# A change to a kernel

A Trainium2 kernel in raw Bass for eight cores. Each change is traced through the code before it is run; then its result is given, and at the end why.

## The inputs

From the reference program:

~~~python
kernel_name = 'mk_early_fusion_d2_tok_img768_r4_0912c6'
~~~

The reference program's inputs, by name, type and shape, before any split over the cores:

~~~text
x: float32 [32, 3, 64, 64]
txt: float32 [32, 77, 192]
L0_tok_W: float32 [192, 768]
L0_tok_b: float32 [192]
L0_attn_qkv_weight: float32 [576, 192]
L0_attn_qkv_bias: float32 [576]
L0_attn_proj_weight: float32 [192, 192]
L0_attn_proj_bias: float32 [192]
L0_ffn_gate_w: float32 [8, 192]
L0_ffn_shared_gate: float32 [2, 768, 192]
L0_ffn_shared_up: float32 [2, 768, 192]
L0_ffn_shared_down: float32 [2, 192, 768]
L0_ffn_routed_gate: float32 [8, 768, 192]
L0_ffn_routed_up: float32 [8, 768, 192]
L0_ffn_routed_down: float32 [8, 192, 768]
L1_attn_W_in: float32 [192, 1548]
L1_attn_conv_w: float32 [4, 1548]
L1_attn_theta_raw: float32 [1, 1, 12, 64, 1]
L1_attn_w_int_raw: float32 [1, 1, 6, 2, 64, 1]
L1_attn_decay_slopes: float32 [12]
L1_attn_score_scale: float32 [12]
L1_attn_score_bias: float32 [12]
L1_attn_phase_scale: float32 [12]
L1_attn_gated_norm_weight: float32 [1536]
L1_attn_W_readout: float32 [12, 128, 384]
L1_attn_W_gate: float32 [192, 1536]
L1_attn_W_out: float32 [2304, 192]
L1_ffn_ln1_g: float32 [192]
L1_ffn_ln1_b: float32 [192]
L1_ffn_qkv_w: float32 [576, 192]
L1_ffn_proj_w: float32 [192, 192]
L1_ffn_proj_b: float32 [192]
L1_ffn_ln2_g: float32 [192]
L1_ffn_ln2_b: float32 [192]
L1_ffn_gate_w: float32 [8, 192]
L1_ffn_gate_b: float32 [8]
L1_ffn_w1: float32 [8, 768, 192]
L1_ffn_b1: float32 [8, 768]
L1_ffn_w2: float32 [8, 192, 768]
L1_ffn_b2: float32 [8, 192]
~~~

## The kernel

This version passes the check below. Parts that the changes do not touch are left out, as marked.

~~~python
from contextlib import ExitStack, contextmanager
import numpy as np
import concourse.bass as bass
from concourse import mybir
F32 = mybir.dt.float32
BF16 = mybir.dt.bfloat16
I32 = mybir.dt.int32
ALU = mybir.AluOpType
ACT = mybir.ActivationFunctionType
X = mybir.AxisListType.X
NCORES = 8
BALL, NP_, NTXT, D = 32, 16, 77, 192
B = BALL // NCORES
L = NP_ + NTXT
T = B * L
TP = 124
TPG = 3
SPG = 4
GT = TP * TPG
G = T // GT
NTILE = T // TP
D1 = D - 128
KP = 768
HEADS, HD = 12, 16
HID, NE = 768, 8
IC = HID // 128
assert GT == SPG * L and G * GT == T and G == 1
class Core:
    def __init__(self, nc, ctx):
        self.nc = nc
        self.cleared = []
        self.stored = nc.alloc_semaphore("stored")
        self.H = self.sb(ctx, "H", [TP, NTILE * D])
        self.x0 = self.sb(ctx, "x0", [128, T])
        self.x1 = self.sb(ctx, "x1", [128, T])
        self.gmax = self.sb(ctx, "gmax", [128, 2])
        self.wmax = self.sb(ctx, "wmax", [128, 2])
        self.ident = self.sb(ctx, "ident", [128, 128])
        self.ones_row = self.sb(ctx, "ones_row", [1, 128])
        self.eps5 = self.sb(ctx, "eps5", [128, 1])
        self.eps6 = self.sb(ctx, "eps6", [128, 1])
        self.eps10 = self.sb(ctx, "eps10", [128, 1])
        self.kbd = self.sb(ctx, "kbd", [128, HEADS // 4, SPG, 4, L])
        self.vo = self.sb(ctx, "vo", [L, SPG, HEADS, HD + 1])
        self.PS = ctx.enter_context(nc.psum_tensor("PS", [128, 8, 512], F32))
    def sb(self, ctx, name, shape, dt=F32):
        return ctx.enter_context(self.nc.sbuf_tensor(name, shape, dt))
    def keep_busy(self, pe, count, bank=7):
        unit = self.ident[:, :].bitcast(BF16)
        for _ in range(count):
            pe.matmul(self.PS[:, bank, 0:256], unit[:, 0:128], unit[:, :], start=True, stop=True)
    def sem(self, ctx, name):
        self.sems.append(self.nc.alloc_semaphore(name))
        return self.sems[-1]
    @contextmanager
    def phase(self, last=False):
        self.sems = []
        with ExitStack() as ctx:
            yield ctx
        if last:
            return
        for sem in self.sems:
            self.nc.gpsimd.sem_clear(sem)
        self.nc.extend_free_semaphores([sem.num for sem in self.cleared])
        self.cleared = self.sems
NTT = 22
TTP = BALL * NTXT // NTT
NPT = BALL * NP_ // 128
NST = NTT + NPT
def rows_of(first, count):
    at = first
    while at < first + count:
        n = min(first + count, (at // TP + 1) * TP) - at
        yield at - first, at % TP, at // TP, n
        at += n
def embed(k, a, loads, mw, aw):
    nc = k.nc
    KC = KP // 128
    with k.phase() as ctx:
        NE_ = BALL * NP_ + D
# ... lines 81 to 87 stand in the diff
        sd, rs, nb = (k.sb(ctx, "em_" + n, [128, NST + NTILE]) for n in ("sd", "rs", "nb"))
        xt = k.sb(ctx, "em_xt", [TP, NTILE, D])
        chunk_in = [k.sem(ctx, f"em_chunk_in{c}") for c in range(KC)]
        text_in = [k.sem(ctx, f"em_text_in{g}") for g in range(4)]
        weight_in = [k.sem(ctx, f"em_weight_in{c}") for c in range(2)]
        fixed_in = k.sem(ctx, "em_fixed_in")
        unit_in = k.sem(ctx, "em_unit_in")
        consts = k.sem(ctx, "em_consts")
        mm = k.sem(ctx, "em_mm")
        ev = k.sem(ctx, "em_ev")
        joined = k.sem(ctx, "em_joined")
        stats = k.sem(ctx, "em_stats")
        aggr = [k.sem(ctx, f"em_aggr{g}") for g in range(6)]
        sd_ready = [k.sem(ctx, f"em_sd_ready{g}") for g in range(6)]
        rs_set = [k.sem(ctx, f"em_rs_set{g}") for g in range(6)]
# ... lines 103 to 109 stand in the diff
        TEXT = (0, 1, 2, 3)
        IMAGE, OWN = 4, 5
# ... lines 112 to 130 stand in the diff
                    text(g)
                    pixels(2 * g)
                    pixels(2 * g + 1)
                sp.dma_start(bp[:, :], a["tok_b"]).then_inc(fixed_in, 16)
                text(TEXT[-1])
                sp.dma_start(k.ident[:, :], a["c_ident"]).then_inc(unit_in, 16)
                for q in range(B):
                    for row, p, t, n in rows_of(q * L + NP_, NTXT):
                        sp.dma_start(k.H[p:p + n, t * D:(t + 1) * D], a["txt"][q, row:row + n, :]).then_inc(joined, 16)
                for c in range(2):
                    sp.dma_start(*aw.loads[c]).then_inc(weight_in[c], 16)
                loads(sp)
# ... lines 143 to 149 stand in the diff
                po.memset(k.kbd[:, :, :, :, :], 0.0)
                for u in range(SPG):
                    po.memset(k.vo[:, u, :, HD:HD + 1], 1.0)
            @block.vector
            def _(v):
                v.memset(k.ones_row[:, :], 1.0).then_inc(consts, 1)
                v.memset(k.eps5[:, :], 1e-5).then_inc(consts, 1)
                v.memset(k.eps6[:, :], 1e-6).then_inc(consts, 1)
# ... lines 158 to 164 stand in the diff
                        v.wait_ge(text_in[g], 16)
                    if g == OWN:
# ... lines 167 to 173 stand in the diff
                    for x in range(lo, hi):
                        v.bn_aggr(mv[0:p, x, :], st[0:p, x, :]).then_inc(aggr[g], 1)
                def scale_of(g):
                    lo, hi, p = groups[g]
                    v.wait_ge(sd_ready[g], 1)
# ... lines 179 to 200 stand in the diff
                spread_of(0)
# ... lines 202 to 224 stand in the diff
                v.tensor_reduce(k.gmax[0:D1, 1:2], k.PS[0:D1, 5, 0:TTP + 128], X, ALU.max)
            @block.tensor
            def _(pe):
                pe.wait_ge(consts, 3)
                for c in range(KC):
                    pe.wait_ge(chunk_in[c], 16)
                    for m in range(NPT):
                        pe.matmul(k.PS[:, m, 0:D], xp[:, c, m * 128:(m + 1) * 128], wp[:, c, :], start=(c == 0), stop=False)
                pe.wait_ge(fixed_in, 16)
# ... lines 234 to 251 stand in the diff
                mw.load_small(act)
                def root(g):
                    lo, hi, p = groups[g]
                    act.wait_ge(aggr[g], hi - lo)
                    act.activation(sd[0:p, lo:hi], mv[0:p, lo:hi, 1], ACT.Sqrt, bias=k.eps5[0:p, :]).then_inc(sd_ready[g], 1)
                def sizes(g):
# ... lines 258 to 274 stand in the diff
                act.preload_act_table_set("natural_log_exp_and_others")
                act.wait_ge(x_turned, 1)
                act.activation(k.x0[:, :], k.PS[:, 6, 0:GT], ACT.Copy)
                act.activation(k.x1[0:D1, :], k.PS[0:D1, 7, 0:GT], ACT.Copy)
class Spread:
    def __init__(self, k, ctx, tag):
        self.st = k.sb(ctx, tag + "st", [TP, NTILE * 6])
        self.mv = k.sb(ctx, tag + "mv", [TP, NTILE * 2])
    def sums(self, v, src, t):
        return v.bn_stats(self.st[:, t * 6:(t + 1) * 6], src[:, t * D:(t + 1) * D])
    def aggregate(self, v, t):
        return v.bn_aggr(self.mv[:, t * 2:t * 2 + 2], self.st[:, t * 6:t * 6 + 6])
class Column:
    def __init__(self, k, ctx, tag, gain):
        self.gain = gain
        self.gb = k.sb(ctx, tag + "gb", [128, 4])
        self.gb_in = k.nc.alloc_semaphore(tag + "gb_in")
    def load(self, sp):
        for n, ap in enumerate(self.gain):
            sp.dma_start(self.gb[0:128, n:n + 1], ap[0:128, :]).then_inc(self.gb_in, 16)
            sp.dma_start(self.gb[0:D1, n + 2:n + 3], ap[128:D, :]).then_inc(self.gb_in, 16)
class Norm:
    def __init__(self, k, ctx, tag, src, xt, keep=None, gain=None, spread=None, column=None, again=False):
        self.k, self.src, self.xt, self.keep, self.gain = k, src, xt, keep, gain
        self.known = spread is not None
        self.spread = spread if self.known else Spread(k, ctx, tag)
        self.st, self.mv = self.spread.st, self.spread.mv
        self.sd = k.sb(ctx, tag + "sd", [TP, NTILE])
        self.rs = k.sb(ctx, tag + "rs", [TP, NTILE])
        self.column = column
        self.again = again
        self.gb = column.gb if column else k.sb(ctx, tag + "gb", [128, 4])
        self.stats = k.sem(ctx, tag + "stats")
        self.aggr = k.sem(ctx, tag + "aggr")
        self.sd_ready = k.sem(ctx, tag + "sd_ready")
        self.rs_ready = k.sem(ctx, tag + "rs_ready")
        self.xt_ready = k.sem(ctx, tag + "xt_ready")
        self.turned = k.sem(ctx, tag + "turned")
        self.gb_in = column.gb_in if column else k.sem(ctx, tag + "gb_in")
        self.x0_ready = k.sem(ctx, tag + "x0_ready")
        self.x1_ready = k.sem(ctx, tag + "x1_ready")
    def load(self, sp):
        if self.gain and not self.column:
            for n, ap in enumerate(self.gain):
                sp.dma_start(self.gb[0:128, n:n + 1], ap[0:128, :]).then_inc(self.gb_in, 16)
                sp.dma_start(self.gb[0:D1, n + 2:n + 3], ap[128:D, :]).then_inc(self.gb_in, 16)
    def vector(self, v, wait=None):
        mv, src = self.mv, self.src
        if not self.known:
            for t in range(NTILE):
                if wait is not None:
                    v.wait_ge(wait, t + 1)
                self.spread.sums(v, src, t).then_inc(self.stats, 1)
            for t in range(NTILE):
                v.wait_ge(self.stats, t + 1)
                self.spread.aggregate(v, t).then_inc(self.aggr, 1)
        v.wait_ge(self.sd_ready, 1)
        v.reciprocal(self.rs[:, :], self.sd[:, :]).then_inc(self.rs_ready, 1)
        v.wait_ge(self.rs_ready, 1)
        for t in range(NTILE):
            dst = self.xt[:, t, :] if self.keep is None else self.keep[:, t * D:(t + 1) * D]
            v.tensor_scalar(dst, src[:, t * D:(t + 1) * D], mv[:, t * 2:t * 2 + 1],
                            self.rs[:, t:t + 1], ALU.subtract, ALU.mult).then_inc(self.xt_ready, 1)
    def tensor(self, pe):
        k = self.k
        for j in range(NTILE):
            pe.wait_ge(self.xt_ready, j + 1)
            pe.transpose(k.PS[:, 0, j * TP:(j + 1) * TP], self.xt[:, j, 0:128], k.ident[0:TP, 0:TP])
            ins = pe.transpose(k.PS[0:D1, 1, j * TP:(j + 1) * TP], self.xt[:, j, 128:D], k.ident[0:TP, 0:TP])
        ins.then_inc(self.turned, 1)
        k.keep_busy(pe, 5)
        self.done(pe)
    def root(self, act):
        if not self.known:
            act.wait_ge(self.aggr, NTILE)
        var = self.mv[:, :].rearrange("p (t s) -> p t s", s=2)[:, :, 1]
        if self.again:
            act.activation(self.sd[:, :], var, ACT.Sqrt, scale=1.0 + 1e-5, bias=self.k.eps10[0:TP, :]).then_inc(self.sd_ready, 1)
            return
        act.activation(self.sd[:, :], var, ACT.Sqrt, bias=self.k.eps5[0:TP, :]).then_inc(self.sd_ready, 1)
    def rows_a(self, act):
# ... lines 356 to 358 left out
        act.wait_ge(self.turned, 1)
        if self.gain:
            act.activation(k.x0[:, :], k.PS[:, 0, 0:GT], ACT.Identity, scale=gb[:, 0:1], bias=gb[:, 1:2]).then_inc(self.x0_ready, 1)
        else:
            act.activation(k.x0[:, :], k.PS[:, 0, 0:GT], ACT.Copy).then_inc(self.x0_ready, 1)
    def rows_b(self, v):
# ... lines 365 to 367 left out
        v.wait_ge(self.turned, 1)
# ... lines 369 to 372 left out
    def done(self, e):
# ... lines 374 to 376 left out
    def __init__(self, k, ctx, tag, w, proj, home=None):
# ... lines 378 to 388 left out
def attention(k, tag, resid, aw, spread, smooth=False, sync_work=None, pool_work=None, twice=None, twice_column=None, setup=None):
# ... lines 390 to 394 left out
    EARLY = 2 * 128
    HALF = 64
    ROWS = (slice(0, HALF), slice(HALF, 128), slice(0, HALF))
    VA = HD + 1
    RING = 4
    with k.phase() as ctx:
# ... lines 401 to 414 left out
        if twice:
            rows = qT[0:TP, 0:2, :].rearrange("p a n -> p (a n)")[:, 0:NTILE * D].rearrange("p (t d) -> p t d", d=D)
            outer = Norm(k, ctx, tag + "no_", k.H, None, keep=resid, spread=spread)
            inner = Norm(k, ctx, tag + "ni_", k.H, rows, gain=twice, spread=spread, column=twice_column, again=True)
        names = ("smooth_ln", "smooth_sum", "smooth_exp", "smooth_cs", "smooth_inv", "smoothed", "x_smoothed",
                 "q_mm", "k_mm", "r_mm", "q_ev", "k_ev_a", "k_ev_v", "v_mm", "v_ev", "s_mm", "q_rest", "mx_ready",
                 "s_free", "p_ready", "p_turned", "pt_ready", "o_mm", "rz_ready", "o_ready", "o_turned", "ot_ready",
                 "y_mm", "y_added", "stats", "rows_set", "ones_set")
        s = {n: k.sem(ctx, tag + n) for n in names}
        SB, KB, RB, TB, TO, OB = (0, 1, 2), 3, 5, (4, 5), 3, (6, 7)
        def after(e, sem, count):
            if count > 0:
                e.wait_ge(s[sem], count)
        def ready(e):
            e.wait_ge(aw.w_in, 16 * (2 if smooth else 4))
        def keys_of(c):
            rows, bank = (ROWS[c], KB) if c < 2 else (slice(HALF, 128), RB)
            return k.PS[rows, bank, 0:GT].rearrange("p (s l) -> p s l", s=SPG)
        def share_of(c, j):
            rows = ROWS[c] if c < 2 else slice(HALF, 128)
# ... lines 435 to 441 left out
        with nc.Block() as block:
# ... lines 443 to 460 left out
            def _(v):
                if inner:
# ... lines 463 to 465 left out
                    inner.done(v)
                if smooth:
# ... lines 468 to 485 left out
                    for part in (slice(0, EARLY), slice(EARLY, WC)):
                        for c, (ww, n) in enumerate(((w0, 128), (w1, D1))):
                            v.tensor_scalar(ww[0:n, part], ww[0:n, part], sm[0:n, 12 + c:13 + c], None, ALU.mult).then_inc(s["smoothed"], 1)
                ready(v)
# ... lines 490 to 496 left out
                def shift(n):
                    h = n % RING
                    v.wait_ge(s["s_mm"], n + 1)
                    v.tensor_reduce(mx[:, h, :], scores_of(n), X, ALU.max).then_inc(s["mx_ready"], 1)
# ... lines 501 to 527 left out
                for j in range(TPG):
# ... lines 529 to 532 left out
                    spread.sums(v, resid, j).then_inc(s["stats"], 1)
                    v.wait_ge(s["stats"], j + 1)
                    spread.aggregate(v, j)
            @block.scalar
            def _(act):
                if inner:
                    inner.root(act)
                    outer.root(act)
                    inner.rows_a(act)
                if smooth:
# ... lines 543 to 549 left out
                    for c, (xx, n) in enumerate(((k.x0, 128), (k.x1, D1))):
                        act.activation(xx[0:n, :], xx[0:n, :], ACT.Copy, scale=sm[0:n, 14 + c:15 + c]).then_inc(s["x_smoothed"], 1)
                if setup:
                    setup_first(act)
                ready(act)
                if not smooth:
                    act.preload_act_table(ACT.Exp)
                def keep_q():
                    act.wait_ge(s["q_mm"], 1)
                    act.activation(qT[:, 0, :], k.PS[:, SB[0], 0:GT], ACT.Copy).then_inc(s["q_ev"], 1)
                def keep_last_q():
                    act.wait_ge(s["r_mm"], 1)
                    act.activation(qT[0:HALF, 2, :], k.PS[0:HALF, RB, 0:GT], ACT.Copy).then_inc(s["q_ev"], 1)
                def keep_k():
                    act.wait_ge(s["k_mm"], 1)
                    for j in range(4):
                        ins = act.activation(kbd[ROWS[0], 0, :, j, :], keys_of(0), ACT.Copy, scale=share_of(0, j))
# ... lines 567 to 571 left out
                def turned_p(n):
                    act.wait_ge(s["p_turned"], n + 1)
                    after(act, "o_mm", n - RING + 1)
                    act.activation(PT[:, n % RING, :, :], k.PS[0:L, TB[n % 2], 0:4 * L].rearrange("p (j l) -> p j l", j=4),
                                   ACT.Copy).then_inc(s["pt_ready"], 1)
                def turned_out(u):
                    act.wait_ge(s["o_turned"], u + 1)
                    act.activation(oT0[:, u * L:(u + 1) * L], k.PS[:, TO, 0:L], ACT.Copy)
                    act.activation(oT1[0:D1, u * L:(u + 1) * L], k.PS[0:D1, TO, L:2 * L], ACT.Copy).then_inc(s["ot_ready"], 1)
# ... lines 581 to 596 left out
            def _(pe):
                if inner:
                    k.keep_busy(pe, 10)
                    inner.tensor(pe)
                else:
                    k.keep_busy(pe, 26)
                ready(pe)
# ... lines 604 to 606 left out
                def block_of(b):
                    wc = slice(b * 128, (b + 1) * 128)
# ... lines 609 to 611 left out
                def values(u):
                    t = slice(u * L, (u + 1) * L)
# ... lines 614 to 628 left out
                def turn(n):
                    after(pe, "pt_ready", n - 1)
                    pe.wait_ge(s["p_ready"], n + 1)
                    for j in range(4):
                        ins = pe.transpose(k.PS[0:L, TB[n % 2], j * L:(j + 1) * L], P[:, n % RING, j, :], k.ident[0:L, 0:L])
                    ins.then_inc(s["p_turned"], 1)
# ... lines 635 to 659 left out
                for n in range(NU):
                    if n + 3 < NU:
                        scores(n + 3)
                    turn(n)
# ... lines 664 to 667 left out
                    if n >= NU - 3:
                        k.keep_busy(pe, 3, SB[0])
                def project(j):
                    pe.wait_ge(s["ot_ready"], ((j + 1) * TP - 1) // L + 1)
                    t = slice(j * TP, (j + 1) * TP)
# ... lines 673 to 677 left out
                k.keep_busy(pe, 3, TB[0])
# ... lines 679 to 684 left out
                k.keep_busy(pe, 10, TB[0])
SLOTS = 3
LOW_AHEAD = 1
class ExpertBuffers:
    def __init__(self, k, ctx, tag, up, down, n_up, gate, gate_b=None):
# ... lines 690 to 723 left out
    def low(self, po, e):
        h = e % SLOTS
        every = slice(0, self.n_up)
# ... lines 727 to 729 left out
        po.tensor_tensor(self.dl[:, h, :], self.fd[:, h, :], self.high(self.fd, h, slice(0, IC * D)), ALU.subtract).then_inc(self.down_low, 1)
def nc_sem(k, name):
    return k.nc.alloc_semaphore(name)
class Router:
    def __init__(self, k, ctx, tag, cw, on_softmax, eb, norm, b2=None, n_cols=NE):
# ... lines 735 to 747 left out
        self.done = 0
# ... lines 749 to 763 left out
    def logits(self, pe):
        k, eb = self.k, self.eb
        pe.wait_ge(eb.gate_in, 16 * eb.n_gate)
        for t in range(NTILE):
            y = k.PS[0:TP, self.BANK, t * NE:(t + 1) * NE]
            c = slice(t * TP, (t + 1) * TP)
            pe.matmul(y, k.x0[:, c], eb.g0[:, :], start=True, stop=False)
            ins = pe.matmul(y, k.x1[0:D1, c], eb.g1[:, :], start=False, stop=True)
            if t < NTILE - 1:
                k.keep_busy(pe, 2, 5)
# ... lines 774 to 785 left out
    def scalar(self, act):
        k, eb = self.k, self.eb
        act.activation(eb.xh[:, :], k.x0[:, :], ACT.Copy).then_inc(self.x_high, 1)
        act.wait_ge(self.norm.x1_ready, 1)
        act.activation(eb.xr[0:D1, :], k.x1[0:D1, :], ACT.Copy).then_inc(self.x_high, 1)
        act.wait_ge(self.l_mm, 1)
        act.activation(self.lg[:, :, :], k.PS[0:TP, self.BANK, 0:NTILE * NE].rearrange("p (t e) -> p t e", e=NE),
                       ACT.Copy).then_inc(self.l_ready, 1)
        act.wait_ge(self.shifted, 1)
        act.activation(self.pr[:, :, :], self.pr[:, :, :], ACT.Exp).then_inc(self.exp_ready, 1)
    def turned_weights(self, act):
        act.wait_ge(self.cw_turned, 1)
        act.activation(self.cwT[:, :], self.k.PS[0:NTILE * NE, self.BANK, 0:TP], ACT.Copy).then_inc(self.cwT_ready, 1)
    def after(self, v, ins):
        self.done += 1
        ins.then_inc(self.step, 1)
        v.wait_ge(self.step, self.done)
    def shift(self, v):
# ... lines 804 to 812 left out
        self.norm.done(v)
# ... lines 814 to 819 left out
        self.after(v, v.tensor_reduce(self.r1[:, 0, :], lg[:, :, :], X, ALU.max))
        v.tensor_tensor(self.pr[:, :, :], lg[:, :, :], self.over(0), ALU.subtract).then_inc(self.shifted, 1)
    def normalise(self, v):
        v.wait_ge(self.exp_ready, 1)
        if self.on_softmax:
            self.after(v, v.tensor_reduce(self.r1[:, 1, :], self.pr[:, :, :], X, ALU.add))
            self.after(v, v.reciprocal(self.r1[:, 2, :], self.r1[:, 1, :]))
            self.after(v, v.tensor_tensor(self.pr[:, :, :], self.pr[:, :, :], self.over(2), ALU.mult))
    def best(self, v, n):
# ... lines 829 to 833 left out
        self.after(v, v.tensor_reduce(self.r1[:, 3, :], src[:, :, :], X, ALU.max))
        self.after(v, v.tensor_tensor(cand[:, :, :], src[:, :, :], self.over(3), ALU.is_equal))
        self.after(v, v.tensor_tensor(cand[:, :, :], cand[:, :, :], self.rank[:, :, :], ALU.mult))
        self.after(v, v.tensor_reduce(self.r1[:, 4, :], cand[:, :, :], X, ALU.max))
        self.after(v, v.tensor_tensor(oh[:, :, :], cand[:, :, :], self.over(4), ALU.is_equal))
    def weights(self, v):
# ... lines 840 to 842 left out
        self.after(v, v.tensor_reduce(r1[:, 5, :], pr[:, :, :], X, ALU.add))
# ... lines 844 to 849 left out
    def add_biases(self, v, t):
        v.wait_ge(self.b_mm, t + 1)
        r = self.k.H[:, t * D:(t + 1) * D]
        v.tensor_tensor(r, self.k.PS[0:TP, self.BANK, 0:D], r, ALU.add).then_inc(self.b_added, 1)
def experts(k, tag, cw, n_exp, eb, gated, on_softmax, src, spread, out=None, gain=None, add_in=False, b1=None, b2=None, sync_more=None,
# ... lines 855 to 858 left out
    NB = 3
# ... lines 860 to 868 left out
    with k.phase(last=out is not None) as ctx:
# ... lines 870 to 872 left out
        hi = k.sb(ctx, tag + "hi", [128, NB, GT], BF16)
        lo = k.sb(ctx, tag + "lo", [128, NB, GT], BF16)
# ... lines 875 to 887 left out
        stats = k.sem(ctx, tag + "stats")
        def after(e, sem, count):
            if count > 0:
                e.wait_ge(sem, count)
        with nc.Block() as block:
            @block.sync
            def _(sp):
# ... lines 895 to 903 left out
                if out is not None:
                    for j in (0, 2):
                        sp.wait_ge(y_added, (n_exp - 1) * TPG + j + 1)
                        sp.dma_start(out[:, j, :], k.H[:, j * D:(j + 1) * D]).then_inc(k.stored, 16)
                    sp.wait_ge(k.stored, 16 * TPG)
            @block.gpsimd
            def _(po):
                if add_in:
                    po.tensor_tensor(k.H[:, :], k.H[:, :], src[:, :], ALU.add).then_inc(added, 1)
# ... lines 913 to 917 left out
            def _(pe):
                def first(e, c):
# ... lines 920 to 931 left out
                    for q in range(NQ):
                        w = slice(q * HID + c * 128, q * HID + (c + 1) * 128)
# ... lines 934 to 941 left out
                def second(e, c):
# ... lines 943 to 947 left out
                    w = slice(c * D, (c + 1) * D)
                    dh = eb.high(fd, h, w)
                    for j in range(TPG):
# ... lines 951 to 953 left out
                        t = slice(j * TP, (j + 1) * TP)
                        pe.matmul(y, hi[:, c % NB, t], dh, start=(c == 0 and j != 1), stop=False)
                        pe.matmul(y, hi[:, c % NB, t], dl[:, h, w], start=False, stop=False)
                        ins = pe.matmul(y, lo[:, c % NB, t], dh, start=False, stop=(c == IC - 1 and j != 0))
# ... lines 958 to 962 left out
                k.keep_busy(pe, 8)
# ... lines 964 to 976 left out
                if out is None:
                    k.keep_busy(pe, 18, GATE[1])
            @block.scalar
            def _(act):
                norm.root(act)
# ... lines 982 to 988 left out
                for e in range(n_exp):
                    for c in range(IC):
# ... lines 991 to 1002 left out
                        act.activation(hi[:, c % NB, :], up_bank(n), ACT.Copy).then_inc(hi_ready, 1)
                if out is None:
                    act.preload_act_table(ACT.Sqrt)
                else:
                    act.wait_ge(y_added, (n_exp - 1) * TPG + 2)
                    act.dma_start(out[:, 1, :], k.H[:, D:2 * D]).then_inc(k.stored, 16)
            @block.vector
            def _(v):
                def add(e, j):
# ... lines 1012 to 1019 left out
                    r = k.H[:, j * D:(j + 1) * D]
# ... lines 1021 to 1024 left out
                for e in range(n_exp):
                    for c in range(IC):
# ... lines 1027 to 1042 left out
                        v.tensor_tensor(lo[:, c % NB, :], up_bank(n), hi[:, c % NB, :], ALU.subtract).then_inc(lo_ready, 1)
                        if e > 0 and 2 <= c < 2 + TPG:
                            add(e - 1, c - 2)
                for j in range(TPG):
                    add(n_exp - 1, j)
                    if out is None and j > 0:
                        v.wait_ge(y_added, (n_exp - 1) * TPG + j)
                        spread.sums(v, k.H, j - 1).then_inc(stats, 1)
                if out is None:
                    v.wait_ge(y_added, n_exp * TPG)
                    spread.sums(v, k.H, TPG - 1).then_inc(stats, 1)
                    for j in range(TPG):
                        v.wait_ge(stats, j + 1)
# ... lines 1056 to 1061 left out
EX = 3 * HH
# ... lines 1063 to 1071 left out
        sb = lambda n, shape: k.sb(ctx, tag + n, shape)
# ... lines 1073 to 1112 left out
def mixer_setup(k, ctx, mw):
    par, hp, tw = mw.par, mw.hp, mw.tw
    s = {n: k.sem(ctx, "mm_" + n) for n in ("par_a", "par_v", "th_v", "tw_a", "par_ready", "tw_ready")}
    def first(act):
        act.wait_ge(mw.small_in, 16 * len(mw.small_loads))
        act.activation(par[:, TH, :], par[:, TH, :], ACT.Exp, scale=-1.0).then_inc(s["par_a"], 1)
        act.activation(par[:, PSA, :], par[:, PSC, :], ACT.Abs).then_inc(s["par_a"], 1)
        act.activation(par[:, STH, :], par[:, PSC, :], ACT.Sign).then_inc(s["par_a"], 1)
        act.activation(hp[:, 3:4], hp[:, 2:3], ACT.Abs).then_inc(s["tw_a"], 1)
# ... lines 1122 to 1152 left out
def memory_mixer(k, tag, mw, spread, sync_work):
# ... lines 1154 to 1156 left out
    with k.phase() as ctx:
        wi0, wi1, wg0, wg1, wr, wo, cwt = mw.wi0, mw.wi1, mw.wg0, mw.wg1, mw.wr, mw.wo, mw.cwt
        par, hp, tw, ones, mean = mw.par, mw.hp, mw.tw, mw.ones, mw.mean
        sb = lambda n, *shape: k.sb(ctx, tag + n, [128, *shape])
# ... lines 1161 to 1176 left out
        norm = Norm(k, ctx, tag + "n_", k.H, yg[0:TP, 0, :, :].rearrange("p a n -> p (a n)")[:, 0:NTILE * D].rearrange("p (t d) -> p t d", d=D),
                    spread=spread)
        gt = k.kbd[:, :, :, :, :].rearrange("p c s j l -> p (c s j l)").rearrange("p (c i n) -> p c i n", c=NKC, i=2)
        names = ("sel_in", "z_mm", "tap_a", "tap_v", "z_taken", "z0_ready", "z_ready", "q_ready", "az_ready", "d_ready",
# ... lines 1181 to 1183 left out
                 "gs_ready", "th_ready", "y_ready", "tile_mm", "h_added", "stats")
        s = {n: k.sem(ctx, tag + n) for n in names}
        ORDER = (1, 2, 3, 4, 5, 0, 6, 7, 8, 9, 10, 11, 12)
        PLACE = {m: i for i, m in enumerate(ORDER)}
# ... lines 1188 to 1193 left out
        EARLY = 4
# ... lines 1195 to 1207 left out
        def after(e, sem, count):
            if count > 0:
                e.wait_ge(s[sem], count)
        def loaded(e):
            e.wait_ge(mw.w_in, 16 * len(mw.loads))
        with nc.Block() as block:
# ... lines 1214 to 1219 left out
            def _(pe):
                k.keep_busy(pe, 10)
                norm.tensor(pe)
                loaded(pe)
                def conv(m):
# ... lines 1225 to 1227 left out
                    if m == 0:
                        for q in range(SPG):
                            wc, t = slice(q * 128, (q + 1) * 128), slice(q * L, (q + 1) * L)
# ... lines 1231 to 1234 left out
                    wc = slice((m + SPG - 1) * 128, (m + SPG) * 128)
                    pe.matmul(conv_out(m), wi0[:, wc], k.x0[:, :], start=True, stop=False)
                    pe.matmul(conv_out(m), wi1[:, wc], k.x1[:, :], start=False, stop=True).then_inc(s["z_mm"], 1)
                def gate(g):
                    after(pe, "g_ready", GBPREV[g] + 1)
                    after(pe, "z_taken", GBTAKEN[g])
                    wc = slice(g * 128, (g + 1) * 128)
# ... lines 1242 to 1267 left out
                def readout(c, q):
# ... lines 1269 to 1275 left out
                    if q == 2:
                        for half in range(2):
                            at = slice(half * EX + 128, half * EX + EX)
                            for part in range(2):
                                for i in range(2):
                                    rows = slice(64 * i, 64 * i + 64)
                                    ins = pe.matmul(k.PS[rows, RO[n % 2] + half, 0:GT], wr[rows, c, part, at],
# ... lines 1283 to 1286 left out
                    for part in range(2):
                        for i in range(2):
                            rows = slice(64 * i, 64 * i + 64)
# ... lines 1290 to 1299 left out
                def out_product(n, j):
# ... lines 1301 to 1304 left out
                    t = slice(j * TP, (j + 1) * TP)
# ... lines 1306 to 1336 left out
                for c in range(NKC):
                    if c + 2 < NKC:
                        spread(c + 2, 0)
                    if c == LAST:
                        early_squares()
                        pe.wait_ge(s["zw_ready"], NKC)
                        k.keep_busy(pe, 16, WB)
# ... lines 1344 to 1351 left out
                k.keep_busy(pe, 8)
# ... lines 1353 to 1360 left out
            def _(act):
                norm.root(act)
# ... lines 1363 to 1365 left out
                def tap(m):
                    act.wait_ge(s["z_mm"], PLACE[m] + 1)
                    act.activation(zdst(m), conv_out(m), ACT.Copy, scale=cwt[:, m, KS - 1:KS]).then_inc(s["tap_a"], 1)
# ... lines 1369 to 1374 left out
                def softplus_start():
# ... lines 1376 to 1378 left out
                    act.activation(sa[:, :], st[:, :], ACT.Abs).then_inc(s["sp_a"], 1)
# ... lines 1380 to 1384 left out
                def size(c):
                    act.wait_ge(s["z_ready"], c + 1)
                    act.activation(dd[:, c, :], zz[:, c, 0, :], ACT.Abs).then_inc(s["az_ready"], 1)
# ... lines 1388 to 1401 left out
                def magnitude(c):
                    act.wait_ge(s["zw_ready"], c + 1)
                    act.activation(zw[:, 1, :], zw[:, 0, :], ACT.Abs).then_inc(s["aw_ready"], 1)
# ... lines 1405 to 1409 left out
                def keep(c, q):
                    n = 3 * c + q
                    act.wait_ge(s["ro_mm"], 2 * n + 2)
                    if q < 2:
                        act.activation((zz, yg)[q][:, c, :, :], read_out(n), ACT.Copy).then_inc(s["kept"], 1)
                        return
                    act.activation(dr[:, c, :, :], read_out(n), ACT.Copy).then_inc(s["kept"], 1)
# ... lines 1417 to 1494 left out
            def _(v):
# ... lines 1496 to 1500 left out
                def taps(m):
                    n = 1 if m == 0 else SPG
                    at = PLACE[m]
                    v.wait_ge(s["tap_a"], at + 1)
                    zs = zdst(m).rearrange("p (s l) -> p s l", s=n)
                    ps = conv_out(m).rearrange("p (s l) -> p s l", s=n)
                    for q in range(1, KS):
                        ins = v.scalar_tensor_tensor(zs[:, :, q:L], ps[:, :, 0:L - q], cwt[:, m, KS - 1 - q:KS - q], zs[:, :, q:L],
                                                     ALU.mult, ALU.add)
                        if q < KS - 1:
                            ins.then_inc(s["tap_v"], 1)
                            v.wait_ge(s["tap_v"], 2 * at + q)
# ... lines 1513 to 1536 left out
                def refine(c):
                    at = c - EARLY
# ... lines 1539 to 1541 left out
                    v.wait_ge(s["late_v"], at + 1)
# ... lines 1543 to 1618 left out
                for j in range(TPG):
                    v.wait_ge(s["tile_mm"], (2, 2, 3)[j])
                    h = k.H[:, j * D:(j + 1) * D]
                    v.scalar_tensor_tensor(h, out_tile(j), rs[0:TP, j:j + 1], h, ALU.mult, ALU.add).then_inc(s["h_added"], 1)
                    v.wait_ge(s["h_added"], j + 1)
                    spread.sums(v, k.H, j).then_inc(s["stats"], 1)
                    v.wait_ge(s["stats"], j + 1)
# ... lines 1626 to 1655 left out
def program(nc, a, out):
    with ExitStack() as ctx:
# ... lines 1658 to 1660 left out
        with ExitStack() as part:
# ... lines 1662 to 1675 left out
            attention(k, "at1_", k.H, aw, spread, smooth=True, sync_work=expert_loads, pool_work=first_low, setup=mw)
            experts(k, "ex1_", cw, NE + 2, eb, True, True, k.H, spread, sync_more=mw.load_part, pool_more=mw.scale,
# ... lines 1678 to 1700 left out
def layout(x):
# ... lines 1702 to 1712 left out
    a["patches"] = x["x"].reshape(BALL, 3, 4, 16, 4, 16).transpose(3, 5, 1, 0, 2, 4).reshape(KP, BALL * NP_)
    a["tokWT"] = x["L0_tok_W"].T
    a["tok_b"] = x["L0_tok_b"].reshape(1, D)
    a["txt"] = x["txt"]
# ... lines 1717 to 1785 left out
def kernel(**inputs):
# ... lines 1787 to 1791 left out
    for core in range(NCORES):
        order = np.roll(np.arange(BALL), -core * B)
        mine = dict(shared)
        own = patches.reshape(KP, BALL, NP_)[:, order].reshape(KP // 128, 128, BALL * NP_)
        mine["emb"] = np.ascontiguousarray(np.concatenate([own, tok_w], axis=2).transpose(1, 0, 2))
        mine["txt"] = np.ascontiguousarray(shared["txt"][order])
# ... lines 1798 to 1802 left out
~~~

## The check

Each version is built for the chip and then run in the instruction-level simulator with its race detector on. The run must end, and the outputs must be finite and agree with the reference within bounds. A version can fail by a data race, a semaphore race, a deadlock, NaN or inf, wrong values, a read of memory that it has not written, or a refusal by the build. The simulator fills memory that was never written with NaN and refuses most reads of bytes that still belong to an earlier tile. The race detector takes semaphore waits and drains, with what follows from them, as order. Queue order serves between TensorE's matmuls and transposes, except in the row-tile case below; on another engine it does not order a compute instruction's write after an earlier compute instruction's read, whatever the distance. It also counts as data races, when nothing orders them, two engines on one PSUM bank and 32-partition quadrant, reads included; two matmuls from different row tiles of one tiling mode into one bank and quadrant; and two Pool instructions in which different Q7 cores both read or both write the same 16 partitions, the cores being counted from each operand's start partition. A wait on an engine's compute instruction covers its earlier compute instructions. Most reads of SBUF or PSUM bytes last written under another tensor's name are refused, padding included.

## Change 1, to the kernel above

~~~diff
--- before.py
+++ after.py
@@ -81,7 +81,8 @@
         emb = mw.wr[:, :, :, :].rearrange("p c i n -> p (c i n)")[:, 0:KC * NE_].rearrange("p (c n) -> p c n", c=KC)
         xp, wp = emb[:, :, 0:BALL * NP_], emb[:, :, BALL * NP_:NE_]
         bp = k.sb(ctx, "bp", [1, D])
-        tok = k.sb(ctx, "tok", [128, NST, D])
+        tok = k.sb(ctx, "tok", [TTP, NTT + 4, D])
+        own = k.sb(ctx, "em_own", [128, D])
         mag = k.sb(ctx, "em_mag", [128, NPT, D])
         st = k.sb(ctx, "em_st", [128, NST + NTILE, 6])
         mv = k.sb(ctx, "em_mv", [128, NST + NTILE, 2])
@@ -103,7 +104,8 @@
         rs_ready = [k.sem(ctx, f"em_rs_ready{g}") for g in range(6)]
         normed = [k.sem(ctx, f"em_normed{g}") for g in range(5)]
         halved = k.sem(ctx, "em_halved")
-        am_ready = k.sem(ctx, "em_am_ready")
+        text_top = k.sem(ctx, "em_text_top")
+        image_top = k.sem(ctx, "em_image_top")
         turned = k.sem(ctx, "em_turned")
         xt_ready = k.sem(ctx, "em_xt_ready")
         x_turned = k.sem(ctx, "em_x_turned")
@@ -112,19 +114,19 @@
         edges = (0, 6, 12, 17, NTT)
         groups = tuple((edges[g], edges[g + 1], TTP) for g in TEXT) + ((NTT, NST, 128), (NST, NST + NTILE, TP))
         n_text = len([1 for q in range(B) for _ in rows_of(q * L + NP_, NTXT)])
+        def slot(x):
+            return x + max(g for g in TEXT if edges[g] <= x)
         def row_of(x):
-            return k.H[:, (x - NST) * D:(x - NST + 1) * D] if x >= NST else tok[0:(TTP if x < NTT else 128), x, :]
-        def size_of(g, tiles):
-            if g == IMAGE:
-                return mag[:, tiles, :]
-            return tok[0:TTP, tiles, :]
+            if x >= NST:
+                return k.H[:, (x - NST) * D:(x - NST + 1) * D]
+            return tok[:, slot(x), :] if x < NTT else k.PS[:, x - NTT, 0:D]
         with nc.Block() as block:
             @block.sync
             def _(sp):
                 txt = a["txt"].rearrange("b l d -> (b l) d").rearrange("(p t) d -> p t d", t=NTT)
                 def text(g):
                     at = slice(edges[g], edges[g + 1])
-                    sp.dma_start(tok[0:TTP, at, :], txt[:, at, :]).then_inc(text_in[g], 16)
+                    sp.dma_start(tok[:, slot(edges[g]):slot(edges[g + 1] - 1) + 1, :], txt[:, at, :]).then_inc(text_in[g], 16)
                 def pixels(c):
                     sp.dma_start(emb[:, c, :], a["emb"][:, c, :]).then_inc(chunk_in[c], 16)
                 for g in TEXT[:-1]:
@@ -143,7 +145,7 @@
                 sp.wait_ge(ev, 1)
                 for q in range(B):
                     for row, p, t, n in rows_of(q * L, NP_):
-                        sp.dma_start(k.H[p:p + n, t * D:(t + 1) * D], tok[q * NP_ + row:q * NP_ + row + n, NTT, :]).then_inc(joined, 16)
+                        sp.dma_start(k.H[p:p + n, t * D:(t + 1) * D], own[q * NP_ + row:q * NP_ + row + n, :]).then_inc(joined, 16)
                 sp.wait_ge(joined, 16 * (n_text + B))
             @block.gpsimd
             def _(po):
@@ -158,7 +160,7 @@
                 v.memset(k.x1[D1:128, :], 0.0).then_inc(consts, 1)
                 v.wait_ge(consts, 4)
                 v.memset(k.x1[D1:D1 + 1, :], 1.0)
-                done = {"stats": 0, "halved": 0}
+                done = {"stats": 0}
                 def spread_of(g):
                     lo, hi, p = groups[g]
                     if g in TEXT:
@@ -167,7 +169,9 @@
                         v.wait_ge(joined, 16 * (n_text + B))
                     for x in range(lo, hi):
                         if g == IMAGE:
-                            v.wait_ge(ev, x - lo + 1)
+                            v.wait_ge(mm, x - lo + 1)
+                            if x == lo:
+                                v.wait_ge(ev, 1)
                         v.bn_stats(st[0:p, x, :], row_of(x)).then_inc(stats, 1)
                     done["stats"] += hi - lo
                     v.wait_ge(stats, done["stats"])
@@ -179,22 +183,17 @@
                     v.reciprocal(rs[0:p, lo:hi], sd[0:p, lo:hi]).then_inc(rs_set[g], 1)
                     v.wait_ge(rs_set[g], 1)
                     v.scalar_tensor_tensor(nb[0:p, lo:hi], mv[0:p, lo:hi, 0], -1.0, rs[0:p, lo:hi], ALU.mult, ALU.mult).then_inc(rs_ready[g], 1)
-                def largest(g):
-                    lo, hi = (0, NPT) if g == IMAGE else groups[g][0:2]
-                    v.wait_ge(normed[g], hi - lo)
-                    if g in TEXT[1:]:
-                        lo -= 1
-                    while hi - lo > 1:
-                        h = (hi - lo) // 2
-                        top = size_of(g, slice(hi - h, hi))
-                        ins = v.tensor_tensor(top, top, size_of(g, slice(lo, lo + h)), ALU.max)
-                        lo += h
-                        if hi - lo > 1 or g in TEXT[:-1]:
-                            ins.then_inc(halved, 1)
-                            done["halved"] += 1
-                            v.wait_ge(halved, done["halved"])
-                    if g in (TEXT[-1], IMAGE):
-                        ins.then_inc(am_ready, 1)
+                def largest_text(g):
+                    lo, hi = slot(edges[g]) - min(g, 1), slot(edges[g + 1] - 1) + 1
+                    v.wait_ge(normed[g], edges[g + 1] - edges[g])
+                    if g > 0:
+                        v.wait_ge(text_top, g)
+                    v.tensor_reduce(tok[:, hi, :], tok[:, lo:hi, :].rearrange("p t d -> p d t"), X, ALU.max).then_inc(text_top, 1)
+                def largest_image():
+                    v.wait_ge(normed[IMAGE], NPT)
+                    v.tensor_tensor(mag[:, 2:4, :], mag[:, 2:4, :], mag[:, 0:2, :], ALU.max).then_inc(halved, 1)
+                    v.wait_ge(halved, 1)
+                    v.tensor_tensor(mag[:, 3, :], mag[:, 3, :], mag[:, 2, :], ALU.max).then_inc(image_top, 1)
                 def largest_weight(c, n):
                     v.wait_ge(weight_in[c], 16)
                     v.tensor_reduce(k.wmax[0:n, c:c + 1], (aw.w0, aw.w1)[c][0:n, :], X, ALU.max, apply_absolute_value=True)
@@ -202,23 +201,23 @@
                 scale_of(0)
                 spread_of(1)
                 scale_of(1)
-                largest(0)
+                largest_text(0)
                 spread_of(2)
                 scale_of(2)
-                largest(1)
+                largest_text(1)
                 spread_of(3)
                 scale_of(3)
-                largest(2)
+                largest_text(2)
                 spread_of(IMAGE)
                 scale_of(IMAGE)
-                largest(3)
+                largest_text(3)
                 spread_of(OWN)
                 largest_weight(0, 128)
                 scale_of(OWN)
                 for t in range(NTILE):
                     v.tensor_scalar(xt[:, t, :], row_of(NST + t), mv[0:TP, NST + t, 0:1], rs[0:TP, NST + t:NST + t + 1],
                                     ALU.subtract, ALU.mult).then_inc(xt_ready, 1)
-                largest(IMAGE)
+                largest_image()
                 largest_weight(1, D1)
                 v.wait_ge(turned, 1)
                 v.tensor_reduce(k.gmax[:, 0:1], k.PS[:, 4, 0:TTP + 128], X, ALU.max)
@@ -234,18 +233,18 @@
                 for m in range(NPT):
                     pe.matmul(k.PS[:, m, 0:D], k.ones_row[:, :], bp[:, :], start=False, stop=True).then_inc(mm, 1)
                 pe.wait_ge(unit_in, 16)
-                def turn(at, tile, p, c):
-                    pe.wait_ge(am_ready, at + 1)
+                def turn(ready, count, tile, p, c):
+                    pe.wait_ge(ready, count)
                     pe.transpose(k.PS[:, 4, c], tile[:, 0:128], k.ident[0:p, 0:p])
                     return pe.transpose(k.PS[0:D1, 5, c], tile[:, 128:D], k.ident[0:p, 0:p])
-                turn(0, tok[0:TTP, NTT - 1, :], TTP, slice(0, TTP))
+                turn(text_top, len(TEXT), tok[:, slot(NTT - 1) + 1, :], TTP, slice(0, TTP))
                 k.keep_busy(pe, 7, 0)
                 for j in range(NTILE):
                     pe.wait_ge(xt_ready, j + 1)
                     pe.transpose(k.PS[:, 6, j * TP:(j + 1) * TP], xt[:, j, 0:128], k.ident[0:TP, 0:TP])
                     ins = pe.transpose(k.PS[0:D1, 7, j * TP:(j + 1) * TP], xt[:, j, 128:D], k.ident[0:TP, 0:TP])
                 ins.then_inc(x_turned, 1)
-                turn(1, mag[:, NPT - 1, :], 128, slice(TTP, TTP + 128)).then_inc(turned, 1)
+                turn(image_top, 1, mag[:, NPT - 1, :], 128, slice(TTP, TTP + 128)).then_inc(turned, 1)
                 k.keep_busy(pe, 6, 0)
             @block.scalar
             def _(act):
@@ -258,17 +257,17 @@
                     lo, hi, p = groups[g]
                     act.wait_ge(rs_ready[g], 1)
                     for x in range(lo, hi):
-                        at = x - lo if g == IMAGE else x
-                        act.activation(size_of(g, slice(at, at + 1))[:, 0, :], tok[0:p, x, :], ACT.Abs,
+                        act.activation(mag[:, x - lo, :] if g == IMAGE else row_of(x), row_of(x), ACT.Abs,
                                        scale=rs[0:p, x:x + 1], bias=nb[0:p, x:x + 1]).then_inc(normed[g], 1)
                 act.preload_act_table(ACT.Sqrt)
                 act.wait_ge(consts, 3)
-                for g in TEXT:
+                for g in TEXT[:-1]:
                     root(g)
                     sizes(g)
-                for m in range(NPT):
-                    act.wait_ge(mm, m + 1)
-                    act.activation(tok[:, NTT + m, :], k.PS[:, m, 0:D], ACT.Copy).then_inc(ev, 1)
+                root(TEXT[-1])
+                act.wait_ge(mm, 1)
+                act.activation(own[:, :], k.PS[:, 0, 0:D], ACT.Copy).then_inc(ev, 1)
+                sizes(TEXT[-1])
                 root(IMAGE)
                 sizes(IMAGE)
                 root(OWN)
~~~

### Trace

1. The hunks, in order.
   - `tok` becomes `[TTP, NTT + 4, D]`; a new `own` is `[128, D]`.
   - `am_ready` is replaced by `text_top` and `image_top`.
   - `slot(x)` is new. `row_of` now gives `k.PS[:, x - NTT, 0:D]` for image tiles, banks 0 to 3. `size_of` goes.
   - The text DMAs write the slots of their group.
   - The joined DMAs read `own` instead of `tok[..., NTT, :]`.
   - `done` loses "halved".
   - In `spread_of`, the image waits on `mm`, plus one wait on `ev`.
   - `largest` splits into `largest_text` (one `tensor_reduce` each) and `largest_image`; the calls are renamed.
   - On TensorE, `turn` takes a semaphore and a count.
   - On ScalarE, `sizes` reads `row_of(x)`. The four evacuations become one copy of bank 0 into `own`, placed before `sizes(TEXT[-1])`.

2. Constants. TTP = 32*77/22 = 112, NPT = 512/128 = 4, NST = 26, edges (0, 6, 12, 17, 22). `tok` held 26 tiles before and holds 26 slots now, so per partition only `own` grows, by 768 bytes. That is small, and the total cannot be formed from the printed lines.

3. Slots. `slot` adds the group number: x = 0..5 gives 0..5, 6..11 gives 7..12, 12..16 gives 14..18, and 17..21 gives 20..24. The free slots are 6, 13, 19 and 25. The DMA for g = 1 writes `tok[:, 7:13, :]`, six tiles, matching `txt[:, 6:12, :]`. For g = 3 it writes 20:25, five tiles. The shapes agree.

4. `largest_text`. For g = 0, lo = 0 and hi = 6: it reads 0..5 and writes 6. For g = 1, lo = 7 - 1 = 6 and hi = 13: it reads the earlier top in 6 and tiles 7..12, and writes 13. For g = 2 it reads 13..18 and writes 19. For g = 3 it reads 19..24 and writes 25. Each read slot has been written: tiles by DMA and then in place by ScalarE under `normed[g]` (6, 6, 5, 5 increments, the counts awaited), tops by the previous reduce under `v.wait_ge(text_top, g)`. The view is [112, 192, n], reduced over the last axis into [112, 192]. `turn` reads slot(21) + 1 = 25 after `text_top` reaches 4. No unwritten slot is touched.

5. In-place Abs on text. Could ScalarE overwrite a tile that `bn_stats` still reads? `rs_ready[g]` is incremented after `v.wait_ge(stats, done["stats"])` in the same group, so the read is complete. Closed.

6. `own`. It is written after `mm` >= 1 from `k.PS[:, 0, 0:D]`, with `ev` incremented at completion. The sync queue waits `ev` >= 1 and reads rows up to 4*16 = 64. Only the first image tile is needed, since each core's own images come first through `np.roll`. Written before read, under its own name.

7. Does the new order deadlock? ScalarE goes root(3), `mm` >= 1, copy, `sizes(3)`, root(IMAGE), sizes(IMAGE). VectorE goes spread 3, scale 3, `largest_text(2)`, then waits for `ev`. root(3) needs `aggr[3]` from spread 3, and the copy needs only TensorE. `mm` comes from products that wait on inputs and constants in the printed lines. No cycle appears.

8. PSUM bank 0 between VectorE and ScalarE. The copy and `bn_stats` both read bank 0, and the PSUM rule in the Trainium skill counts two reading engines on one bank and quadrant as a collision. `if x == lo: v.wait_ge(ev, 1)` puts `bn_stats` of bank 0 after the copy. ScalarE's later Abs reads wait for `rs_ready[IMAGE]`, after all four `bn_stats`. That pair is ordered.

9. Banks 1 to 3 between TensorE and VectorE. `bn_stats` of bank m waits `mm` >= m + 1, and the bias matmul with that increment is the bank's last product. While VectorE reads bank 0, TensorE may write banks 1 to 3, which are different banks. VectorE and ScalarE read PSUM legally in fp32, one tensor input each.

10. When may TensorE touch bank 0 again? The image tiles now stay in PSUM until ScalarE's `sizes(IMAGE)` has read them. TensorE's next lines are `turn(text_top, len(TEXT), ...)` into banks 4 and 5, then the unchanged `k.keep_busy(pe, 7, 0)`, whose body writes `self.PS[:, bank, 0:256]`, so bank 0, all partitions, columns 0 to 255. The question is what holds those matmuls behind the ScalarE read of bank 0.
   - The only wait in front, after `unit_in`, is `text_top` >= 4.
   - The fourth increment comes from `largest_text(3)`, which stands after `spread_of(IMAGE)` and `scale_of(IMAGE)` and waits on `normed[3]` >= 5.
   - `normed[3]` covers ScalarE up to `sizes(TEXT[-1])`. `sd_ready[IMAGE]`, awaited in `scale_of(IMAGE)`, covers it up to `root(IMAGE)`. `sizes(IMAGE)` comes after both, and it is released by `rs_ready[IMAGE]`, which VectorE increments just before `largest_text(3)`.
   - The Abs reads' own increment, `normed[IMAGE]`, is awaited only in `largest_image`, and reaches TensorE through `image_top`, in the later `turn`.

   So from `rs_ready[IMAGE]` two branches run apart: ScalarE reads `k.PS[:, 0, 0:192]`, while VectorE reduces and releases TensorE to write `k.PS[:, 0, 0:256]`. Nothing orders the two.

11. Was it ordered before the change? Before it, `tok[:, NTT + m, :]` received every bank, and `spread_of(IMAGE)` awaited `ev` up to 4 ahead of `largest(3)`. The `am_ready` wait therefore proved bank 0 evacuated. With the image tiles read in place, that proof no longer covers the last read of bank 0.

12. Could timing hide it? The reduce covers 192*6 = 1152 elements at one per cycle, over a microsecond, and the first Abs takes some half a microsecond, so the read may well finish first in simulated time. That is no order by semaphore, though, and between two engines the detector accepts only waits, drains and what follows from them. Bytes 0 to 767 of bank 0 are also the same memory, so the overlap is a read against an overwrite as well as a bank conflict.

13. Remaining places. `k.keep_busy(pe, 6, 0)` at the end follows `image_top`, so it lies after the image Abs reads. The `turn` transposes and the x transposes use banks 4 to 7, and no image read touches those. `largest_image` takes the maximum of four tiles in two steps, with `halved` >= 1 between them, and ends in `mag[:, 3, :]`, which `turn` reads as NPT - 1 = 3.

14. Weighing. The arithmetic, slots, shapes and liveness hold. The one fault is the seven filler matmuls into bank 0 with no order against ScalarE's Abs read of `k.PS[:, 0, 0:D]`. It is present on every schedule in terms of order, and a data race on PSUM bank 0 is the forecast.

Verdict before the run: it fails with a data race (chance of passing: 4 in 100).

### Result

The version failed with a data race.

~~~text
PsumBankConflict: PSUM bank conflict (core 0): PE WRITE(PS) and the earlier Activation READ(PS) both use PSUM bank 0, partitions 0-31, and nothing orders them: the earlier instruction is Activation instruction #30 and engine PE is only synchronized with Activation instructions through #29.
Prior Instruction I-329 : ACT Activation wait:S[em_rs_ready4]>=1 out=[dt.float32@em_mag_set:[[768, 128], [1, 192]]] in=[dt.float32@PS_set:[[4096, 128], [1, 192]], dt.float32@em_nb_set+22:[[29, 128], [1, 1]], dt.float32@em_rs_set+22:[[29, 128], [1, 1]], 0] func=ActivationFunctionType.Abs  update:S[em_normed4]++1
Current Instruction I-260 :  PE Matmult out=[dt.float32@PS_set:[[4096, 128], [1, 256]]] in=[dt.bfloat16@ident_set:[[256, 128], [1, 256]], dt.bfloat16@ident_set:[[256, 128], [1, 128]]] start_tensor_calc=True stop_tensor_calc=True tile_size=(128, 128) tile_position=(0, 0) 
~~~

## Trying a fix

Step 10 found this. Instruction #30 is the Abs read of bank 0, columns 0 to 191, behind `em_rs_ready4`; I-260 is a filler of `k.keep_busy(pe, 7, 0)`, and #29 is `root(IMAGE)`. The filler needs a bank without a pending reader: bank 7 is read only after `x_turned`, and no wait is added.

~~~diff
--- before.py
+++ after.py
@@ -239,5 +239,5 @@
                     return pe.transpose(k.PS[0:D1, 5, c], tile[:, 128:D], k.ident[0:p, 0:p])
                 turn(text_top, len(TEXT), tok[:, slot(NTT - 1) + 1, :], TTP, slice(0, TTP))
-                k.keep_busy(pe, 7, 0)
+                k.keep_busy(pe, 7, 7)
                 for j in range(NTILE):
                     pe.wait_ge(xt_ready, j + 1)
~~~

All seven fillers now precede the x transposes on TensorE's own queue, and the transposes overwrite every byte of bank 7 that ScalarE reads after `x_turned`. Banks 0 to 3 stay untouched until `image_top`, which stands behind all four Abs reads, so `k.keep_busy(pe, 6, 0)` may stay. No count or space changes. The remaining risk is a fault hidden behind the first one, in the grown SBUF use or in later lines that are left out; it looks small. Chance of passing: 90 in 100.

The patched version passed the check.

The pass confirms that moving the seven fillers to bank 7 removes the reported conflict and that the check finds no second fault behind it; the patched version was not run on a chip. The patch cures the fault. It adds no wait and gives up no part of the change: the image tiles are still read in place, and the fillers may still run beside those reads.

## Why change 1 failed

The rule that decides the case comes from the PSUM page of the Trainium skill: two engines on one bank and quadrant need an order. Before the change, the awaited evacuations supplied it.

A chip would be exposed as well: by that page colliding reads return wrong data, and the filler overwrites columns that image tile 0 still needs. Whether the timing meets there is not run.

The trace in hindsight. Step 10 decided it, and step 11 correctly named the order before the change.

Step 13 holds: the `turn` transposes use banks 4 and 5 and the x transposes 6 and 7.

Recounted and correct: TTP = 112 rows, NPT = 4 and NST = 26 tiles; slots 6, 13, 19 and 25; 768 bytes; 1152 elements.

Step 12's timing is an estimate that no run shows. The doubts closed in steps 4 to 9 are consistent with the pass of the patched version, which differs from the failing one in the filler's bank alone.

To carry over. When a change lets a PSUM bank be read in place instead of evacuated, check every later access by another engine to the same bank and quadrant, filler matmuls included, for an order, by one wait or through several, behind the last of the new reads and not merely behind the signal that starts them.
